# A change to a kernel

A Trainium2 kernel in raw Bass. Each change is traced through the code before it is run; then its result is given, and at the end why.

## The inputs

From the reference program:

~~~python
kernel_name = 'mk_conv_preact_d4_conv_nchw128_r2_f963cf'
~~~

The reference program's inputs, by name, type and shape:

~~~text
x: float32 [16, 64, 64, 64]
L0_conv_experts: float32 [4, 64, 64, 3, 3]
L0_conv_bias: float32 [4, 64]
L0_conv_w1: float32 [32, 64]
L0_conv_b1: float32 [32]
L0_conv_w2: float32 [4, 32]
L0_conv_b2: float32 [4]
L1_conv_w_d: float32 [64, 64, 9]
L1_conv_b_d: float32 [64]
L1_conv_w_u: float32 [64, 64, 9]
L1_conv_b_u: float32 [64]
L1_conv_w_r: float32 [64, 64, 9]
L1_conv_b_r: float32 [64]
L1_conv_w_l: float32 [64, 64, 9]
L1_conv_b_l: float32 [64]
L2_conv_qk_w: float32 [128, 64]
L2_conv_qk_b: float32 [128]
L2_conv_lepe_w: float32 [64, 1, 3, 3]
L2_conv_lepe_b: float32 [64]
L3_conv_w_d: float32 [64, 64, 9]
L3_conv_b_d: float32 [64]
L3_conv_w_u: float32 [64, 64, 9]
L3_conv_b_u: float32 [64]
L3_conv_w_r: float32 [64, 64, 9]
L3_conv_b_r: float32 [64]
L3_conv_w_l: float32 [64, 64, 9]
L3_conv_b_l: float32 [64]
~~~

## The kernel

This version passes the check below. Parts that the changes do not touch are left out, as marked.

~~~python
from contextlib import ExitStack
import concourse.bass as bass
from concourse import mybir
P = 128
B, C, H, W = 16, 64, 64, 64
HALF = 64
J = 32
GROUPS = 32
KTAPS = 9
NBLK = 5
NB = B // 2
PADJ = 2
# ... lines 13 to 21 left out
    def sem(name):
        taken.append(nc.alloc_semaphore(name=f"{tag}_{name}"))
        return taken[-1]
# ... lines 25 to 29 left out
def sweep_pair(nc, ctx, S, base, w_taps, biases, tag):
    def sb(name, shape, dt=F32):
        return ctx.enter_context(nc.sbuf_tensor(f"{tag}_{name}", shape, dt))
    sem = semaphores(nc, ctx, tag)
# ... lines 34 to 41 left out
    conv = [ctx.enter_context(nc.psum_tensor(f"{tag}_conv{p}", [P, 512], F32)) for p in range(2)]
# ... lines 43 to 54 left out
    def slots(p):
        return slice(base + p * NB, base + (p + 1) * NB)
# ... lines 57 to 64 left out
    with nc.Block() as block:
        @block.sync
        def _(sp):
            sp.wait_ge(w_zeroed, 1)
            for k in range(2):
                blocks = w_raw[:, k, :].rearrange("p (s o c) -> p s o c", s=NBLK, o=2)
                for pi in range(2):
                    for po in range(2):
# ... lines 73 to 75 left out
                        sp.dma_start(blocks[pi * HALF:(pi + 1) * HALF, s0:s1, po, :],
                                     w_taps[k][:, t0:t0 + 2 * (s1 - s0) - 1:2, :]).then_inc(w_loaded, 16)
        @block.gpsimd
        def _(pool):
            for k in range(2):
                for half in range(2):
                    pool.dma_start(bias[half * HALF:(half + 1) * HALF, k:k + 1],
# ... lines 83 to 129 left out
        def _(pe):
            pe.wait_ge(w_ready, 1)
            for k in range(2):
                with pe.Fori(0, STEPS) as i:
                    step = pe.snap(i + (k * STEPS + 1))
                    for p in range(2):
# ... lines 136 to 142 left out
                        for s in range(NBLK):
                            mm = nc.tensor.matmul(out, w_hi[:, k, s * P:(s + 1) * P], x_lo[p][:, s:s + J, :],
                                                  start=False, stop=(s == NBLK - 1))
                        mm.then_inc(conv_done[p], 1)
def relayout(nc, ctx, S, tag):
    MOVES = [[(0, 0, 0, J), (1, 0, 0, J), (0, 1, 0, J // 2)], [(0, 1, J // 2, J), (1, 1, 0, J)]]
    sem = semaphores(nc, ctx, tag)
    moved = [sem(f"moved_{e}") for e in ("dve", "act")]
    def quarter(b, pw, ph, h0, h1):
        src = S[pw * HALF:(pw + 1) * HALF, bass.ds(b + 1, 1), :, :].rearrange("p a (h q) w -> p (a q) h w", q=2)[:, ph, h0:h1]
        dst = S[ph * HALF:(ph + 1) * HALF, bass.ds(b, 1), :, :].rearrange("p a (w q) h -> p (a q) h w", q=2)[:, pw, h0:h1]
# ... lines 154 to 174 left out
WP = W + 2
# ... lines 176 to 184 left out
        self.eng, self.sem, self.count, self.offset = eng, sem, 0, 0
# ... lines 186 to 217 left out
def dyn_conv(nc, ctx, S, x_in, x1_out, experts, bias_k, w1, b1, w2, b2, group_avg):
    def sb(name, shape, dt=F32):
        return ctx.enter_context(nc.sbuf_tensor(f"dc_{name}", shape, dt))
    sem = semaphores(nc, ctx, "dc")
    raw = [sb(f"raw{u}", [P, J, W]) for u in range(PER)]
# ... lines 223 to 232 left out
    zeros = sb("zeros", [P, W])
# ... lines 234 to 246 left out
    conv = [ctx.enter_context(nc.psum_tensor(f"dc_conv{u}", [P, 512], F32)) for u in range(2)]
    tiny = ctx.enter_context(nc.psum_tensor("dc_tiny", [P, 512], F32))
# ... lines 249 to 260 left out
    RES, INP, BOTH = slice(0, 1), slice(1, 2), slice(0, 2)
    def chunk(t, q):
        return t[:, q * CB:(q + 1) * CB, :].rearrange("p i w -> p (i w)")
    def slot_move(n, u, parity, ph, pw):
        part = slice(ph * HALF, (ph + 1) * HALF)
        dst = S[pw * HALF:(pw + 1) * HALF, bass.ds(n + 1, 1), :, :].rearrange("p a (h q) w -> p (a q) h w", q=2)[:, ph]
        src = raw[u][part, :, :].rearrange("p i (w q) -> p q i w", q=2)[:, pw]
        return dst, src, affine[parity][part, 0, RES], affine[parity][part, 1, RES]
# ... lines 269 to 282 left out
    with nc.Block() as block:
        @block.sync
        def _(sp):
            def load(n, u):
                for half in range(2):
                    sp.dma_start(raw[u][half * HALF:(half + 1) * HALF, :, :],
# ... lines 289 to 307 left out
        def _(pool):
            pool.dma_start(avg[:, :], group_avg).then_inc(consts_in, 16)
            for half in range(2):
                pool.dma_start(w1s[half * HALF:(half + 1) * HALF, :], w1).then_inc(consts_in, 16)
                pool.dma_start(bks[half * HALF:(half + 1) * HALF, :], bias_k).then_inc(consts_in, 16)
# ... lines 313 to 319 left out
            def low(n, q):
                u = q % 2
                pool.wait_ge(hi_ready, n * CH + (q + 1))
                nc.gpsimd.tensor_tensor(xz_lo[u][:, :, :, 1:W + 1], xn[:, u, :, :, :],
                                        xz_hi[u][:, :, :, 1:W + 1].bitcast(F32), ALU.subtract).then_inc(lo_ready, 1)
# ... lines 325 to 336 left out
        def _(act):
            act.wait_ge(ex_zeroed, 1)
            for m, pi, po, kh in ((0, 0, 0, 1), (0, 0, 1, 0), (0, 1, 0, 2), (0, 1, 1, 1), (1, 0, 1, 2), (1, 1, 0, 0)):
                for k in range(KE):
                    act.dma_start(ex[pi * HALF:(pi + 1) * HALF, k, 3 * m:3 * m + 3, po * C:(po + 1) * C],
                                   experts[:, k, kh, :, :]).then_inc(ex_in, 16)
            def normalise(t, k, q):
                n, u, x = t * PER + k, q % 2, raw[k % PER]
                scale, shift = affine[(k + 1) % 2][:, 0, INP], affine[(k + 1) % 2][:, 1, INP]
                ev, od = slice(0, HALF), slice(HALF, P)
                act.wait_ge(affine_ready, n + 1)
                wait_from(act, lo_ready, n * CH + (q - 1))
                parts = [(slice(0, P), 0, 0, q * CB, CB), (ev, 1, 0, q * CB + 1, CB), (od, 1, 0, q * CB - 1, CB)]
# ... lines 350 to 355 left out
                for part, m, to, at, rows in parts:
                    nc.scalar.activation(xn[part, u, m, to:to + rows, :], x[part, at:at + rows, :], ACT.Identity,
                                         bias=shift[part, :], scale=scale[part, :]).then_inc(xn_ready, 1)
# ... lines 359 to 390 left out
        def _(pe):
# ... lines 392 to 400 left out
            def products_high(n, q, m):
# ... lines 402 to 407 left out
                for dw in range(3):
                    for j, w in enumerate((w_hi, w_lo)):
                        nc.tensor.matmul(conv[u][:, :], w[:, 3 * m + dw, :], xz_hi[u][:, m, :, dw:dw + W],
                                         start=(m == dw == j == 0), stop=False)
            def products_low(n, q):
                g, u = n * CH + q, q % 2
                pe.wait_ge(lo_ready, g + 1)
                for m in range(2):
                    for dw in range(3):
                        mm = nc.tensor.matmul(conv[u][:, :], w_hi[:, 3 * m + dw, :], xz_lo[u][:, m, :, dw:dw + W],
                                              start=False, stop=(m == 1 and dw == 2))
                mm.then_inc(conv_done, 1)
# ... lines 420 to 447 left out
        def _(dve):
# ... lines 449 to 508 left out
            def split_chunk(n, q):
# ... lines 510 to 512 left out
                nc.vector.tensor_copy(xz_hi[u][:, :, :, 1:W + 1], xn[:, u, :, :, :]).then_inc(hi_ready, 1)
# ... lines 514 to 541 left out
                group_var(n + 1, cols(n))
                residual(n * CH + 0, k % PER, 0)
                split_chunk(n, 2)
                residual(n * CH + 1, k % PER, 1)
                group_affine(n + 1, k % 2, cols(n))
                if not last:
                    gate_mean(k % 2)
                split_chunk(n, 3)
                if not first:
                    to_slot(n - 1, (k - 1) % PER, k % 2)
                if not last:
                    gate_hidden(n + 1)
                residual(n * CH + 2, k % PER, 2)
                if not last:
                    softmax_in(n + 1)
                    mixing_weights(n + 1)
                    mix(n + 1, 0)
                    mix(n + 1, 1)
                    split_chunk(n + 1, 0)
                    mix(n + 1, 2)
                    mix(n + 1, 3)
                    split_weights(n + 1)
            nc.vector.memset(ex[:, :, :, :], 0.0).then_inc(ex_zeroed, 1)
            for t in (*xz_hi, *xz_lo):
                nc.vector.memset(t[:, :, :, :].bitcast(F32), 0.0).then_inc(set_up, 1)
            nc.vector.memset(ones[:, :], 1.0).then_inc(set_up, 1)
            nc.vector.memset(zeros[:, :], 0.0)
            nc.vector.memset(three_halves, 1.5).then_inc(set_up, 1)
            nc.vector.memset(pause, 1.0).then_inc(set_up, 1)
            dve.wait_ge(set_up, 7)
            for q in range(CH):
                input_stats(0, 0, q)
            aggregate("input", 1)
            squares(INP)
            dve.wait_ge(consts_in, 8 * 16)
            group_var(0, INP)
            group_affine(0, 1, INP)
            gate_mean(1)
            gate_hidden(0)
            dve.wait_ge(ex_in, 6 * KE * 16)
            split_chunk(0, 0)
            softmax_in(0)
            mixing_weights(0)
            for k in range(KE):
                mix(0, k)
            split_weights(0)
            walk(dve, sample, chain, PER * PER_LOOP)
            residual(B * CH - 1, B % PER - 1, CH - 1)
            aggregate("result", 0)
            squares(RES)
            group_var(B + 1, RES)
            group_affine(B + 1, 0, RES)
            to_slot(B - 1, (B - 1) % PER, 0)
HEADS, HD = 8, 8
QR = 8
AT_LOOP = 42
PE_TAPS = [(1, 1), (0, 1), (2, 1), (0, 0)]
DVE_TAPS = [(1, 0), (1, 2), (0, 2), (2, 0), (2, 2)]
def attention(nc, ctx, S, x1, x2, x3, consts, cos_k, sin_k, cos_q, sin_q, wqk, bqk, lepe_w, lepe_b):
    def sb(name, shape, dt=F32):
        return ctx.enter_context(nc.sbuf_tensor(f"at_{name}", shape, dt))
    sem = semaphores(nc, ctx, "at")
    xr = sb("xr", [P, J, W])
    G = sb("G", [P, J, W])
    T = sb("T", [P, J + 2, C])
    res = sb("res", [P, C, J])
    kt = [sb(f"kt{u}", [P, 8, W]) for u in range(2)]
    ke = [sb(f"ke{u}", [P, 8, W]) for u in range(2)]
    kcs0 = sb("kcs0", [P, 8, 2, W])
    lepe = [kcs0[:, 4 * u:4 * u + 4, :, :].rearrange("p i s w -> p (i s) w") for u in range(2)]
    tab_k = sb("tab_k", [P, 2, J, J])
    tab_q = sb("tab_q", [P, 2, J])
    qer = sb("qer", [P, 2, 2, QR, C])
    qe, qr = ([qer[:, u, i, :, :] for u in range(2)] for i in range(2))
    kcs = [kcs0[:, :, :, :], qer[:, 1].rearrange("p s h c -> p (s h c)").rearrange("p (i s w) -> p i s w", i=8, s=2)]
    qs = sb("qs", [P, QR, C])
    rzx = qs
    rz = sb("rz", [P, QR * C // P, 2 * HEADS])
    cst = sb("cst", [P, 6, P])
    avg, ident, mask, rot1, rot2, same_j = (cst[:, i, :] for i in range(6))
    wq = sb("wq", [P, P])
    wk = sb("wk", [P, P])
    diag = sb("diag", [P, len(PE_TAPS), P])
    ab = sb("ab", [P, W])
    kvw = sb("kvw", [P, 2, P])
    km = sb("km", [P, 2 * HEADS])
    bk = sb("bk", [P, W])
    ones = sb("ones", [P, 1])
    small = sb("small", [P, 64])
    lw, lb, bq, ks = small[:, 0:9], small[:, 9:10], small[:, 10:11], small[:, 11:12]
    stat = [small[:, 16 + 4 * i:20 + 4 * i].rearrange("p (a b) -> p a b", a=2) for i in range(3)]
    mv, me, gs = stat
    sq, var, guess, sq_pool = (small[:, 28 + 2 * i:30 + 2 * i] for i in range(4))
    three_halves, pause = small[:, 40:42], small[:, 42:43]
    affine = small[:, 36:40].rearrange("p (b a) -> p b a", b=2)
    bn = sb("bn", [P, 2, 4, 6])
    bank = lambda name: ctx.enter_context(nc.psum_tensor(f"at_ps_{name}", [P, 512], F32))
    tk_ps = [bank("tk0"), bank("tk1")]
    q_ps, zb_ps, out0, out1, ab_ps, tiny = (bank(x) for x in ("q", "zb", "out0", "out1", "ab", "tiny"))
    out_ps = [out0, out1]
    zt_ps = zb_ps[:, 0:64].rearrange("p (t h) -> p t h", h=2 * HEADS)
    group_ps, ksp_ps, ks_ps = tiny[:, 0:4].rearrange("p (a b) -> p a b", a=2), zb_ps[:, 0:1], tiny[:, 16:17]
    rot_ps = [tiny[:, 64:128], tiny[:, 128:192]]
    consts_in, set_up = sem("consts_in"), sem("set_up")
    x1_in, x2_ready, x2_stored, res_in, x3_stored = sem("x1_in"), sem("x2_ready"), sem("x2_stored"), sem("res_in"), [sem(f"x3_stored{q}") for q in range(2)]
    g_ready, tr_done, t_ready, k_done = sem("g_ready"), sem("tr_done"), sem("t_ready"), sem("k_done")
    kt_ready, ke_ready, kr_ready, kk_ready, kc_ready, ks_ready = (sem(x) for x in ("kt_ready", "ke_ready", "kr_ready", "kk_ready", "kc_ready", "ks_ready"))
    kv_done, ab_ready, rot_done, kvw_ready = sem("kv_done"), sem("ab_ready"), sem("rot_done"), sem("kvw_ready")
    q_done, qe_ready, qr_ready, qq_ready, qc_ready, qs_ready = (sem(x) for x in ("q_done", "qe_ready", "qr_ready", "qq_ready", "qc_ready", "qs_ready"))
    z_done, rz_ready, rzx_ready, zb_done, qz_ready = sem("z_done"), sem("rz_ready"), sem("rzx_ready"), sem("zb_done"), sem("qz_ready")
    lepe_done, out_done, lepe_ready, taps_done = sem("lepe_done"), sem("out_done"), sem("lepe_ready"), sem("taps_done")
    lepe_begun = sem("lepe_begun")
    out_added, s_done, km_ready = sem("out_added"), sem("s_done"), sem("km_ready")
    me_ready, group_done, var_ready, rstd_ready, affine_ready = ([sem(f"{x}{i}") for i in range(2)] for x in ("me_ready", "group_done", "var_ready", "rstd_ready", "affine_ready"))
    dve_step, pool_step = sem("dve_step"), sem("pool_step")
    RES, INP = 0, 1
    lo, hi = slice(0, HALF), slice(HALF, P)
    def walk(eng, sample, chain=None, per_turn=0):
        sample(0)
        with eng.Fori(0, B - 2) as t:
            if chain:
                chain.turn(t, per_turn)
            sample(t + 1)
        if chain:
            chain.leave(B - 2)
        sample(B - 1)
    def pairs(ap):
        return ap.rearrange("p i (k e) -> p i k e", e=2)
    def table(which, b):
        return tab_k[:, which, b * 8:(b + 1) * 8, :].unsqueeze(3).to_broadcast([P, 8, J, 2])
    def angle(which, c):
        return tab_q[:, which, c * QR:(c + 1) * QR].unsqueeze(2).to_broadcast([P, QR, C])
    def bank_rows(ps):
        return ps[:, :].rearrange("p (h c) -> p h c", h=QR)
    def res_rows(c):
        return res[:, :, c * QR:(c + 1) * QR].rearrange("p c h -> p h c")
    def tap_views(t, c, out):
        kh, kw = t
        c0, c1 = (1 if kh == 0 else 0), (C - 1 if kh == 2 else C)
        return out[:, :, c0:c1], T[:, kw + c * QR:kw + (c + 1) * QR, c0 + kh - 1:c1 + kh - 1]
    def slot_move(m, g, pw):
        part = slice(g * HALF, (g + 1) * HALF)
        dst = S[pw * HALF:(pw + 1) * HALF, bass.ds(m * -1 + B, 1), :, g * 16:(g + 1) * 16].rearrange("p a h w -> p (a h) w")
        src = res[part, :, :].rearrange("p c (w q) -> p q c w", q=2)[:, pw]
        return dst, src, affine[part, 0, RES:RES + 1], affine[part, 1, RES:RES + 1]
    first = lambda m: isinstance(m, int) and m == 0
    last = lambda m: isinstance(m, int) and m == B - 1
    with nc.Block() as block:
        @block.sync
        def _(sp):
            def load_x1(m):
                sp.dma_start(xr[:, :, :].rearrange("p i w -> p (i w)"),
                             x1[bass.ds(m * -1 + (B - 1), 1), :, :].rearrange("a p f -> (a p) f")).then_inc(x1_in, 16)
            def halves(ap, m):
                return [ap[bass.ds(m * -1 + (B - 1), 1)].rearrange("a c h w -> (a c) h w")[:, :, g * J:(g + 1) * J] for g in range(2)]
            def store_x2(m):
                sp.wait_ge(x2_ready, m + 1)
                for half in range(2):
                    sp.dma_start(x2[bass.ds(m * -1 + (B - 1), 1)].rearrange("a c (i q) w -> (a c) q i w", q=2)[:, half],
                                 xr[half * HALF:(half + 1) * HALF, :, :]).then_inc(x2_stored, 16)
            load_x1(0)
            store_x2(0)
            def sample(m):
                before, after = m * 32, m + 1
                if not isinstance(m, int):
                    m = sp.snap(m)
                    before, after = sp.snap(m * 32), sp.snap(m + 1)
                if not last(m):
                    sp.wait_ge(g_ready, after)
                sp.wait_ge(x2_stored, before + 32)
                if not last(m):
                    load_x1(m + 1)
                if not first(m):
                    for q in range(2):
                        sp.wait_ge(x3_stored[q], before)
                    sp.wait_ge(s_done, before)
                for g, src in enumerate(halves(x2, m)):
                    sp.dma_start(res[g * HALF:(g + 1) * HALF, :, :], src).then_inc(res_in, 16)
                if not last(m):
                    store_x2(m + 1)
                sp.wait_ge(out_added, m * 4 + 4)
                for g in range(2):
                    for q in range(2):
                        dst = x3[bass.ds(m * -1 + (B - 1), 1), q * HALF:(q + 1) * HALF, :].rearrange(
                            "a p (i w) -> (a p) i w", i=J)[:, :, g * J:(g + 1) * J]
                        src = res[g * HALF:(g + 1) * HALF, :, :].rearrange("p (i q) w -> p q i w", q=2)[:, q]
                        sp.dma_start(dst, src).then_inc(x3_stored[q], 16)
            walk(sp, sample)
            for q in range(2):
                sp.wait_ge(x3_stored[q], 32 * B)
        @block.gpsimd
        def _(pool):
# ... lines 734 to 740 left out
            for g in range(2):
                part = slice(g * HALF, (g + 1) * HALF)
                pool.dma_start(wq[part, part], wqk[:, 0:W]).then_inc(consts_in, 16)
                pool.dma_start(wk[part, part], wqk[:, W:2 * W]).then_inc(consts_in, 16)
                pool.dma_start(bq[part, :], bqk[0:W].rearrange("(c a) -> c a", a=1)).then_inc(consts_in, 16)
                pool.dma_start(lw[part, :], lepe_w).then_inc(consts_in, 16)
                pool.dma_start(lb[part, :], lepe_b.rearrange("(c a) -> c a", a=1)).then_inc(consts_in, 16)
            pool.dma_start(bk[:, :], bqk[W:2 * W].rearrange("(a k) -> a k", a=1).to_broadcast([P, W])).then_inc(consts_in, 16)
            def rstd(kind, r):
                pool.wait_ge(var_ready[kind], r + 1)
                c = slice(kind, kind + 1)
# ... lines 752 to 760 left out
            def k_sin(m, b):
                pool.wait_ge(kk_ready, m * 4 + (b + 1))
                wait_from(pool, kv_done, m * 4 + (b - 1))
# ... lines 764 to 767 left out
                nc.gpsimd.tensor_tensor(pairs(kcs[b % 2][:, :, 1, :]), pairs(kt[b % 2][:, :, :]), table(1, b),
# ... lines 769 to 794 left out
        def _(act):
            def normalise(m):
                act.wait_ge(affine_ready[INP], m + 1)
                wait_from(act, kv_done, m * 4)
                nc.scalar.activation(G[:, :, :].rearrange("p (i g) w -> p g i w", g=2),
                                     xr[:, :, :].rearrange("p (g i) w -> p g i w", g=2), ACT.Identity, bias=affine[:, 1, INP:INP + 1],
                                     scale=affine[:, 0, INP:INP + 1]).then_inc(g_ready, 1)
            def q_exp(m, c):
                g = m * 4 + c
                act.wait_ge(q_done, g + 1)
                if c == 1:
                    act.wait_ge(kv_done, m * 4 + 4)
# ... lines 807 to 811 left out
                nc.scalar.activation(qr[c % 2][:, :, :], q, ACT.Relu, bias=bq).then_inc(qr_ready, 1)
            def expand(m, c):
                g = m * 4 + c
                act.wait_ge(rz_ready, g + 1)
                wait_from(act, out_done, g)
                nc.scalar.activation(rzx[:, :, :].rearrange("p (t h) (k e) -> p t h k e", h=2, e=HD),
                                     rz[:, :, :].rearrange("p t (h k) -> p t h k", h=2).unsqueeze(4).to_broadcast([P, 4, 2, HEADS, HD]),
                                     ACT.Identity).then_inc(rzx_ready, 1)
            def first_tap(m, c):
                if c == 0:
                    act.wait_ge(kv_done, m * 4 + 4)
                wait_from(act, out_added, m * 4 + (c - 1))
                t = DVE_TAPS[0]
                out, x = tap_views(t, c, lepe[c % 2])
                w = lw[:, 3 * t[0] + t[1]:3 * t[0] + t[1] + 1]
                nc.scalar.activation(out, x, ACT.Identity, bias=lb, scale=w).then_inc(lepe_begun, 1)
            def copy_turned(m, b):
                if b == 0:
                    wait_from(act, q_done, m * 4)
                    wait_from(act, lepe_done, m * 4)
                    wait_from(act, taps_done, m * 4)
                act.wait_ge(tr_done, m * 4 + (b + 1))
                nc.scalar.copy(T[:, 1 + 8 * b:9 + 8 * b, :], bank_rows(tk_ps[b % 2])).then_inc(t_ready, 1)
            def edges(m):
                act.wait_ge(t_ready, m * 6 + 4)
                nc.scalar.copy(T[hi, 0, :], T[lo, J, :]).then_inc(t_ready, 1)
                nc.scalar.copy(T[lo, J + 1, :], T[hi, 1, :]).then_inc(t_ready, 1)
            def k_exp(m, b):
                g = m * 4 + b
                act.wait_ge(kt_ready, g + 1)
                wait_from(act, kk_ready, g - 1)
                nc.scalar.activation(ke[b % 2][:, :, :], kt[b % 2][:, :, :], ACT.Exp).then_inc(ke_ready, 1)
                act.wait_ge(ke_ready, g + 1)
                nc.scalar.activation(kt[b % 2][:, :, :], kt[b % 2][:, :, :], ACT.Relu).then_inc(kr_ready, 1)
            def to_slot(m):
                act.wait_ge(affine_ready[RES], m + 1)
                for pw in range(2):
                    dst, src, scale, shift = slot_move(m, 1, pw)
                    nc.scalar.activation(dst, src, ACT.Identity, bias=shift, scale=scale).then_inc(s_done, 8)
            def sample(m):
                copy_turned(m, 0)
                copy_turned(m, 1)
                copy_turned(m, 2)
                copy_turned(m, 3)
                edges(m)
                k_exp(m, 0)
                k_exp(m, 1)
                k_exp(m, 2)
                k_exp(m, 3)
                if not first(m):
                    to_slot(m - 1)
                q_exp(m, 0)
                first_tap(m, 0)
                expand(m, 0)
                q_exp(m, 1)
                first_tap(m, 1)
                expand(m, 1)
                q_exp(m, 2)
                first_tap(m, 2)
                expand(m, 2)
                q_exp(m, 3)
                first_tap(m, 3)
                expand(m, 3)
                if not last(m):
                    normalise(m + 1)
            act.wait_ge(consts_in, 16 * 16)
            act.wait_ge(set_up, 6)
            normalise(0)
            walk(act, sample)
            to_slot(B - 1)
        @block.tensor
        def _(pe):
            def group(kind, r):
                pe.wait_ge(me_ready[kind], r + 1)
                nc.tensor.matmul(group_ps[:, kind, :], avg, me[:, kind, :], start=True, stop=True).then_inc(group_done[kind], 1)
            def kv(m, b):
                g = m * 4 + b
                pe.wait_ge(kc_ready, g + 1)
                pe.wait_ge(ks_ready, g + 1)
                for i in range(4):
                    nc.tensor.matmul(ksp_ps, kt[b % 2][:, 2 * i:2 * i + 2, :], ones[:, :],
                                     start=(b == 0 and i == 0), stop=(b == 3 and i == 3))
                for i in range(8):
                    mm = nc.tensor.matmul(ab_ps[:, 0:W], kcs[b % 2][:, i, :, :], G[:, b * 8 + i, :],
                                          start=(b == 0 and i == 0), stop=(b == 3 and i == 7))
                mm.then_inc(kv_done, 1)
            def q_chunk(m, c):
                g = m * 4 + c
                if c == 0:
                    pe.wait_ge(t_ready, m * 6 + 6)
                wait_from(pe, qr_ready, g)
                nc.tensor.matmul(q_ps[:, :], wq[:, :], T[:, 1 + c * QR:1 + (c + 1) * QR, :],
                                 start=True, stop=True).then_inc(q_done, 1)
            def tap(m, c, i):
                if i == 0:
                    wait_from(pe, lepe_ready, m * 4 + (c - 1))
                out, x = tap_views(PE_TAPS[i], c, bank_rows(out_ps[c % 2]))
                mm = nc.tensor.matmul(out, diag[:, i, :], x, start=(i == 0), stop=False)
                if i == len(PE_TAPS) - 1:
                    mm.then_inc(lepe_done, 1)
            def z_chunk(m, c):
                g = m * 4 + c
                if c == 0:
                    pe.wait_ge(km_ready, m + 1)
                pe.wait_ge(qq_ready, g + 1)
                wait_from(pe, rz_ready, g)
                tokens = qe[c % 2][:, :, :].rearrange("p (t h) c -> p t (h c)", h=2)
                for i in range(4):
                    mm = nc.tensor.matmul(zt_ps[:, i, :], tokens[:, i, :], km[:, :], start=True, stop=True)
                mm.then_inc(z_done, 1)
            def z_spread(m, c):
                g = m * 4 + c
                pe.wait_ge(rzx_ready, g + 1)
                wait_from(pe, qz_ready, g)
                for i in range(4):
                    mm = nc.tensor.transpose(zb_ps[:, i * P:(i + 1) * P], rzx[:, i * 2:i * 2 + 2, :], ident)
                mm.then_inc(zb_done, 1)
            def out_chunk(m, c):
                g = m * 4 + c
                if c == 0:
                    pe.wait_ge(kvw_ready, m * 2 + 2)
                pe.wait_ge(qc_ready, g + 1)
                pe.wait_ge(qs_ready, g + 1)
                nc.tensor.matmul(out_ps[c % 2][:, :], kvw[:, 0, :], qr[c % 2][:, :, :], start=False, stop=False)
                nc.tensor.matmul(out_ps[c % 2][:, :], kvw[:, 1, :], qs[:, :, :], start=False, stop=True).then_inc(out_done, 1)
            def turn_chunk(m, b):
                if b == 0:
                    pe.wait_ge(g_ready, m + 1)
                if b >= 2:
                    pe.wait_ge(t_ready, m * 6 + (b - 1))
                for i in range(4):
                    row = b * 8 + i * 2
                    mm = nc.tensor.transpose(tk_ps[b % 2][:, i * P:(i + 1) * P], G[:, row:row + 2, :], ident)
                mm.then_inc(tr_done, 1)
            def k_chunk(m, b):
                pe.wait_ge(t_ready, m * 6 + (3 + b if b < 2 else 4))
                if b >= 2:
                    pe.wait_ge(kt_ready, m * 4 + (b - 1))
                for i in range(4):
                    row = b * 8 + i * 2
                    mm = nc.tensor.matmul(tk_ps[b % 2][:, i * P:(i + 1) * P], T[:, 1 + row:3 + row, :], wk[:, :],
                                          start=True, stop=True)
                mm.then_inc(k_done, 1)
# ... lines 955 to 960 stand in the diff
                turn_chunk(m, 2)
                turn_chunk(m, 3)
                k_chunk(m, 0)
                k_chunk(m, 1)
                tap(m, 0, 0)
                q_chunk(m, 0)
                tap(m, 0, 1)
                tap(m, 0, 2)
                k_chunk(m, 2)
                kv(m, 0)
                k_chunk(m, 3)
                tap(m, 0, 3)
                if not first(m):
                    group(RES, m - 1)
                kv(m, 1)
                tap(m, 1, 0)
                tap(m, 1, 1)
                tap(m, 1, 2)
                kv(m, 2)
                kv(m, 3)
                rotate(m)
                z_chunk(m, 0)
                q_chunk(m, 1)
                z_spread(m, 0)
                tap(m, 1, 3)
                z_chunk(m, 1)
                out_chunk(m, 0)
                q_chunk(m, 2)
                z_spread(m, 1)
                tap(m, 2, 0)
                tap(m, 2, 1)
                tap(m, 2, 2)
                if not last(m):
                    group(INP, m + 1)
                tap(m, 2, 3)
                z_chunk(m, 2)
                out_chunk(m, 1)
                q_chunk(m, 3)
                tap(m, 3, 0)
                z_spread(m, 2)
                tap(m, 3, 1)
                tap(m, 3, 2)
                z_chunk(m, 3)
                out_chunk(m, 2)
                tap(m, 3, 3)
                z_spread(m, 3)
                if not last(m):
                    turn_chunk(m + 1, 0)
                    turn_chunk(m + 1, 1)
                out_chunk(m, 3)
            pe.wait_ge(consts_in, 16 * 16)
            pe.wait_ge(set_up, 6 + len(PE_TAPS))
            group(INP, 0)
            turn_chunk(0, 0)
            turn_chunk(0, 1)
            walk(pe, sample)
            group(RES, B - 1)
        @block.vector
        def _(dve):
            chain = Chain(dve, dve_step)
            marks = {}
            def part_stats(kind, x, q):
                nc.vector.bn_stats(bn[:, kind, q, :], x).then_inc(dve_step, 1)
                chain.count += 1
            def stats(kind):
                dve.wait_ge(dve_step, chain.offset + chain.count)
                c = slice(kind, kind + 1)
                chain.carry(pause)
                chain.step(nc.vector.bn_aggr(mv[:, kind, :], bn[:, kind, :, :]))
                chain.step(nc.vector.tensor_tensor(sq[:, c], mv[:, c, 0], mv[:, c, 0], ALU.mult))
                nc.vector.tensor_copy(me[:, c, 0], mv[:, c, 0])
                nc.vector.tensor_tensor(me[:, c, 1], sq[:, c], mv[:, c, 1], ALU.add).then_inc(me_ready[kind], 1)
            def group_var(kind, r):
                c = slice(kind, kind + 1)
                dve.wait_ge(group_done[kind], r + 1)
                chain.step(nc.vector.tensor_copy(gs[:, c, :], group_ps[:, c, :]))
                chain.step(nc.vector.tensor_tensor(sq[:, c], gs[:, c, 0], gs[:, c, 0], ALU.mult))
                chain.step(nc.vector.scalar_tensor_tensor(out=var[:, c], in0=gs[:, c, 1], scalar=GN_EPS, in1=sq[:, c],
                                                          op0=ALU.add, op1=ALU.subtract))
                rsqrt_guess(nc, chain, guess[:, c], sq[:, c], var[:, c]).then_inc(var_ready[kind], 1)
            def group_affine(kind, r):
                c = slice(kind, kind + 1)
# ... lines 1043 to 1053 left out
                part_stats(INP, xr[:, q * 8:(q + 1) * 8, :].rearrange("p i w -> p (i w)"), q)
            def result_stats(m, q):
                if q == 0:
                    dve.wait_ge(out_added, m * 4 + 4)
                part_stats(RES, res[:, q * 16:(q + 1) * 16, :].rearrange("p i w -> p (i w)"), q)
            def to_slot(m):
                group_affine(RES, m)
                dve.wait_ge(affine_ready[RES], m + 1)
                for pw in range(2):
                    dst, src, scale, shift = slot_move(m, 0, pw)
                    nc.vector.tensor_scalar(dst, src, scale, shift, ALU.mult, ALU.add).then_inc(s_done, 8)
            def k_bias(m, b):
                g = m * 4 + b
                dve.wait_ge(k_done, g + 1)
                wait_from(dve, kv_done, g - 1)
                nc.vector.tensor_tensor(kt[b % 2][:, :, :], tk_ps[b % 2][:, :].rearrange("p (i j) -> p i j", i=8),
                                        bk[:, :].unsqueeze(1).to_broadcast([P, 8, W]), ALU.add).then_inc(kt_ready, 1)
            def k_elu(m, b):
                g = m * 4 + b
                k = kt[b % 2]
                dve.wait_ge(kr_ready, g + 1)
                nc.vector.scalar_tensor_tensor(out=k[:, :, :], in0=ke[b % 2][:, :, :], scalar=1.0, in1=k[:, :, :],
                                               op0=ALU.min, op1=ALU.add).then_inc(kk_ready, 1)
            def k_cos(m, b):
                g = m * 4 + b
                k = kt[b % 2]
                dve.wait_ge(kk_ready, g + 1)
                wait_from(dve, kv_done, g - 1)
                if b == 0:
                    wait_from(dve, out_added, m * 4)
                if b == 1:
                    wait_from(dve, out_done, m * 4)
                nc.vector.tensor_tensor(pairs(kcs[b % 2][:, :, 0, :]), pairs(k[:, :, :]), table(0, b), ALU.mult).then_inc(kc_ready, 1)
            def q_elu(m, c):
                g = m * 4 + c
                q = qe[c % 2]
                dve.wait_ge(qr_ready, g + 1)
                nc.vector.scalar_tensor_tensor(out=q[:, :, :], in0=q[:, :, :], scalar=1.0, in1=qr[c % 2][:, :, :],
                                               op0=ALU.min, op1=ALU.add).then_inc(qq_ready, 1)
            def z_eps(m, c):
                dve.wait_ge(z_done, m * 4 + (c + 1))
                marks["z"] = chain.mark(nc.vector.tensor_scalar(rz[:, :, :], zt_ps, 1e-6, None, ALU.add))
            def z_inverse(m, c):
                chain.wait_for(marks["z"])
                nc.vector.reciprocal(rz[:, :, :], rz[:, :, :]).then_inc(rz_ready, 1)
            def q_scale(m, c):
                g = m * 4 + c
                q = qe[c % 2]
                dve.wait_ge(zb_done, g + 1)
                nc.vector.tensor_tensor(q[:, :, :], q[:, :, :], bank_rows(zb_ps), ALU.mult).then_inc(qz_ready, 1)
            def q_cos(m, c):
                g = m * 4 + c
                dve.wait_ge(qz_ready, g + 1)
                nc.vector.tensor_tensor(qr[c % 2][:, :, :], qe[c % 2][:, :, :], angle(0, c), ALU.mult).then_inc(qc_ready, 1)
            def tap(m, c, i):
                t = DVE_TAPS[i]
                out, x = tap_views(t, c, lepe[c % 2])
                w = lw[:, 3 * t[0] + t[1]:3 * t[0] + t[1] + 1]
                if i == 1:
                    dve.wait_ge(lepe_begun, m * 4 + (c + 1))
                else:
                    chain.wait_for(marks["tap"])
                done = nc.vector.scalar_tensor_tensor(out=out, in0=x, scalar=w, in1=out, op0=ALU.mult, op1=ALU.add)
                if i < len(DVE_TAPS) - 1:
                    marks["tap"] = chain.mark(done)
                else:
                    done.then_inc(taps_done, 1)
            def lepe_sum(m, c):
                g = m * 4 + c
                dve.wait_ge(taps_done, g + 1)
                dve.wait_ge(out_done, g + 1)
                nc.vector.tensor_tensor(lepe[c % 2], lepe[c % 2], bank_rows(out_ps[c % 2]), ALU.add).then_inc(lepe_ready, 1)
            def weights(m):
                dve.wait_ge(rot_done, m + 1)
                chain.step(nc.vector.tensor_copy(ks, ks_ps))
                nc.vector.tensor_scalar(km[:, :], mask[:, 0:P:HD], ks, None, ALU.mult).then_inc(km_ready, 1)
                for i in range(2):
                    nc.vector.tensor_tensor(kvw[:, i, :].rearrange("p (g e) -> p g e", g=2),
                                            rot_ps[i].unsqueeze(1).to_broadcast([P, 2, W]),
                                            mask.rearrange("p (g e) -> p g e", g=2), ALU.mult).then_inc(kvw_ready, 1)
            def kv_out(m):
                dve.wait_ge(kv_done, m * 4 + 4)
                chain.step(nc.vector.tensor_copy(ks, ksp_ps))
                nc.vector.tensor_copy(ab[:, :], ab_ps[:, 0:W]).then_inc(ab_ready, 1)
            def sample(m):
                if not first(m):
                    result_stats(m - 1, 0)
                k_bias(m, 0)
                k_elu(m, 0)
                k_bias(m, 1)
                k_cos(m, 0)
                if not first(m):
                    result_stats(m - 1, 1)
                k_elu(m, 1)
                k_cos(m, 1)
                if not first(m):
                    result_stats(m - 1, 2)
                    result_stats(m - 1, 3)
                    stats(RES)
                k_bias(m, 2)
                if not first(m):
                    group_var(RES, m - 1)
                k_elu(m, 2)
                k_bias(m, 3)
                k_cos(m, 2)
                k_elu(m, 3)
                k_cos(m, 3)
                if not last(m):
                    add_x1(m + 1)
                if not first(m):
                    to_slot(m - 1)
                kv_out(m)
                weights(m)
                q_elu(m, 0)
                if not last(m):
                    input_stats(m + 1, 0)
                tap(m, 0, 1)
                if not last(m):
                    input_stats(m + 1, 1)
                z_eps(m, 0)
                z_inverse(m, 0)
                tap(m, 0, 2)
                tap(m, 0, 3)
                tap(m, 0, 4)
                q_scale(m, 0)
                q_elu(m, 1)
                tap(m, 1, 1)
                q_cos(m, 0)
                z_eps(m, 1)
                z_inverse(m, 1)
                tap(m, 1, 2)
                lepe_sum(m, 0)
                tap(m, 1, 3)
                tap(m, 1, 4)
                if not last(m):
                    input_stats(m + 1, 2)
                    input_stats(m + 1, 3)
                    stats(INP)
                q_scale(m, 1)
                q_elu(m, 2)
                q_cos(m, 1)
                tap(m, 2, 1)
                tap(m, 2, 2)
                if not last(m):
                    group_var(INP, m + 1)
                z_eps(m, 2)
                z_inverse(m, 2)
                lepe_sum(m, 1)
                tap(m, 2, 3)
                tap(m, 2, 4)
                q_scale(m, 2)
                q_elu(m, 3)
                q_cos(m, 2)
                tap(m, 3, 1)
                z_eps(m, 3)
                tap(m, 3, 2)
                z_inverse(m, 3)
                lepe_sum(m, 2)
                if not last(m):
                    group_affine(INP, m + 1)
                tap(m, 3, 3)
                tap(m, 3, 4)
                q_scale(m, 3)
                q_cos(m, 3)
                lepe_sum(m, 3)
            nc.vector.memset(wq[:, :], 0.0).then_inc(set_up, 1)
            nc.vector.memset(wk[:, :], 0.0).then_inc(set_up, 1)
# ... lines 1221 to 1240 left out
def attention_constants():
    import numpy as np
    p = np.arange(P)
    j, g = p % HALF, p // HALF
    avg = (j[:, None] // 2 == j[None] // 2) * 0.25
    ident = np.eye(P)
    mask = (g[:, None] == g[None]) * (j[:, None] // HD == j[None] // HD) / float(H * W)
    rot1, rot2 = np.zeros((P, P)), np.zeros((P, P))
    for d in range(W):
        for out in (d, d + HALF):
# ... lines 1251 to 1253 left out
            rot1[HALF + other, out] = -1 if even else 1
            rot2[other, out] = 1 if even else -1
            rot2[HALF + d, out] = 1
    same_j = j[:, None] == j[None]
    mats = np.stack([avg, ident, mask, rot1, rot2, same_j], 1).astype(np.float32)
    theta = (1.0 / np.float32(10000.0) ** (np.arange(W // 2, dtype=np.float32) / np.float32(W // 2))).astype(np.float32)
# ... lines 1260 to 1274 left out
def final_sum(nc, ctx, S, x3, out, x3_buf, loaded):
    out_buf = [ctx.enter_context(nc.sbuf_tensor(f"fs_out{u}", [P, J, W], F32)) for u in range(BUFS)]
    sem = semaphores(nc, ctx, "fs")
# ... lines 1278 to 1287 left out
    def part_sum(which, eng, n, u, half, parity):
        rows = slice(half * 16, half * 16 + 16)
        src, dst = slice(parity * HALF, (parity + 1) * HALF), slice(half * HALF, (half + 1) * HALF)
# ... lines 1291 to 1294 left out
    with nc.Block() as block:
# ... lines 1296 to 1306 left out
        def _(act):
            with act.Fori(0, B // BUFS) as t:
                for u in range(BUFS):
# ... lines 1310 to 1313 left out
                    for half in range(2):
                        act.dma_start(out[bass.ds(n, 1), :, half * J:(half + 1) * J, :].rearrange("a c h w -> (a c) (h w)"),
                                      out_buf[u][half * HALF:(half + 1) * HALF, :, :].rearrange("p h w -> p (h w)")
# ... lines 1317 to 1335 left out
def build(nc, a, out):
    x1 = nc.dram_tensor("x1_scratch", [B, P, J * W], F32, kind="Internal").ap()
    x2 = nc.dram_tensor("x2_scratch", [B, C, H, W], F32, kind="Internal").ap()
    x3 = nc.dram_tensor("x3_scratch", [B, P, J * W], F32, kind="Internal").ap()
    with ExitStack() as whole:
# ... lines 1341 to 1357 left out
        x3_buf = [whole.enter_context(nc.sbuf_tensor(f"x3_buf{u}", [P, J, W], F32)) for u in range(BUFS)]
# ... lines 1359 to 1363 left out
def lay_out(inputs):
    import numpy as np
    a = {k: np.asarray(v) for k, v in inputs.items()}
    a["x"] = a["x"].reshape(B, C, J, 2, W)
# ... lines 1368 to 1377 left out
def kernel(**inputs):
# ... lines 1379 to 1383 left out
    out = nc.dram_tensor("out", [B, C, H, W], F32, kind="ExternalOutput").ap()
# ... lines 1385 to 1387 left out
~~~

## The check

Each version is built for the chip and then run in the instruction-level simulator with its race detector on. The run must end, and the outputs must be finite and agree with the reference within bounds. A version can fail by a data race, a semaphore race, a deadlock, NaN or inf, wrong values, a read of memory that it has not written, or a refusal by the build. The simulator fills memory that was never written with NaN and refuses most reads of bytes that still belong to an earlier tile. The race detector takes semaphore waits and drains, with what follows from them, as order. Queue order serves between TensorE's matmuls and transposes, except in the row-tile case below; on another engine it does not order a compute instruction's write after an earlier compute instruction's read, whatever the distance. It also counts as data races, when nothing orders them, two engines on one PSUM bank and 32-partition quadrant, reads included; two matmuls from different row tiles of one tiling mode into one bank and quadrant; and two Pool instructions in which different Q7 cores both read or both write the same 16 partitions, the cores being counted from each operand's start partition. A wait on an engine's compute instruction covers its earlier compute instructions. Most reads of SBUF or PSUM bytes last written under another tensor's name are refused, padding included.

## Change 1, to the kernel above

~~~diff
--- before.py
+++ after.py
@@ -955,6 +955,9 @@
             def rotate(m):
                 pe.wait_ge(ab_ready, m + 1)
                 nc.tensor.matmul(rot_ps[0], rot1, ab[:, :], start=True, stop=True)
+                for a in range(2):
+                    for g in range(2):
+                        nc.tensor.matmul(rot_ps[0][a*64:(a+1)*64, :], rot2[g*64:(g+1)*64, 0:64], ab[g*64:(g+1)*64, :], start=True, stop=True)
                 nc.tensor.matmul(rot_ps[1], rot2, ab[:, :], start=True, stop=True)
                 nc.tensor.matmul(ks_ps, same_j, ks, start=True, stop=True).then_inc(rot_done, 1)
             def sample(m):
~~~

### Trace

1. The diff has one hunk, in `rotate(m)` on TensorE. Between the `rot_ps[0]` matmul with `rot1` and the `rot_ps[1]` matmul with `rot2`, it adds four matmuls over `a, g` in {0,1}. Each writes `rot_ps[0][a*64:(a+1)*64, :]`, which is columns 64:128 of bank `tiny`. The stationary operand is `rot2[g*64:(g+1)*64, 0:64]` and the moving operand is `ab[g*64:(g+1)*64, :]`. All carry `start=True, stop=True`. No semaphore, buffer, pool or allocation changes.

2. Shapes and legality. `rot2` is `cst[:, 4, :]`, [128,128] F32, so its slice is [64,64] with K=64 and M=64. `ab = sb("ab", [P, W])` with W=64, so its slice is [64,64] with the same K=64 and N=64. The output is 64 partitions by 64 columns: 256 bytes inside one 2 KiB bank. Row starts are 0 and 64, and output starts are 0 and 64. The Trainium skill's TensorE page takes the row tile from the operands' start partition and the column tile from the output's, at 0/32/64/96, so tile positions (64g, 64a) are legal. The build has no visible reason to refuse.

3. Are the operands written before the first read? `pe.wait_ge(ab_ready, m + 1)` stands above the new lines. `ab_ready` is incremented by `nc.vector.tensor_copy(ab[:, :], ab_ps[:, 0:W])`, which fills all 128 partitions. `rot2` is covered by `pe.wait_ge(consts_in, 16 * 16)` before `walk`, and the old `rot_ps[1]` matmul already reads all of it. No unwritten bytes are read.

4. Could another engine be on bank `tiny` during the new writes? VectorE reads it in `group_var` (`group_ps`) and in `weights` (`ks_ps`, `rot_ps`). In `sample(m)` on VectorE, `group_var(RES, m - 1)` precedes `kv_out(m)`, whose `ab_ready` increment therefore covers it. `weights(m)` starts with `dve.wait_ge(rot_done, m + 1)`, and `rot_done` sits on the `ks_ps` matmul, later than all four new ones. For m=1, `ab_ready >= 2` comes after `weights(0)` in VectorE's stream. `group_var(INP, m + 1)` reads after `group(INP, m + 1)`, and it too precedes the next `ab_ready`. No clash with VectorE arises for m=0, a middle m, or m=15.

5. Does order hold among the new matmuls themselves? The loop for m=0 gives:
   - a=0, g=0: rows 0..63, output partitions 0..63, tile (0,0).
   - a=0, g=1: rows 64..127, output partitions 0..63, tile (64,0).
   - a=1, g=0: rows 0..63, output partitions 64..127, tile (0,64).
   - a=1, g=1: rows 64..127, output partitions 64..127, tile (64,64).

   The first two share the bank `tiny`, quadrants 0 and 1, and even the same bytes (columns 64:128), yet come from different row tiles of one 64×64 mode. The last two do the same in quadrants 2 and 3.

6. What would order tile (0,0) against tile (64,0)? Queue order is the only candidate, since the loop body has no `then_inc` and no `wait_ge`. The check's terms exclude it across row tiles of one tiling mode in one bank and quadrant. The skill's PSUM page also says different row tiles may not access one PSUM bank at the same time and that software must keep them apart; two such writes into one bank and quadrant raise the collision error. The suspicion therefore stands: an unordered pair of writes in one bank and quadrant, present at the first `rotate(0)` and in all 16 samples.

7. Values, separately. With `start=True` on both g trips, g=1 overwrites g=0, and both overwrite the `rot1` product. The last write is `rot2[64:128, 0:64].T @ ab[64:128]`. By `rot2[HALF + d, out] = 1` that block holds the identity, so `rot_ps[0]` ends as the lower half of `ab`, not the rotated combination. `weights(m)` then puts it into `kvw[:, 0, :]`, and `out_chunk` uses it. Wrong output would follow if the run went on, so there are two faults here.

8. Other neighbours. `first_mm` on the new matmuls clears bits in `tiny`, but every group there is a single `start=True, stop=True` matmul, so no open accumulation is broken. No semaphore counts change, so no wait starves.

9. Weighing. The row-tile conflict is certain on every schedule, and it is met at the second added matmul, well before any output can be compared. The wrong `rot_ps[0]` contents rank second. The forecast is a data race reported on bank `tiny` between the g=0 and g=1 matmuls.

Verdict before the run: it fails with a data race (chance of passing: 2 in 100).

### Result

The version failed with a data race.

~~~text
PsumBankConflict: PSUM bank conflict (core 0): PE WRITE(at_ps_tiny) and the earlier PE WRITE(at_ps_tiny) both use PSUM bank 7, partitions 0-31, and nothing orders them: the earlier instruction is PE instruction #8853 and engine PE is only synchronized with PE instructions through #8851. PSUM collision: two Tensor Engine matmuls from different row tiles (stationary operands at SBUF partitions 0 and 64, tiling mode 64x64) write the same PSUM bank quadrant (partitions 0-63 and 0-63) without ordering. The PE array runs different row tiles of one tiling mode concurrently; on trn2 this is NRT error 1004 (PSUM_COLLISION) at 4 or more fp32 columns per matmul and silently wrong sums at 1-2 columns.
Prior Instruction I-4558 :  PE Matmult out=[dt.float32@at_ps_tiny_set+64:[[512, 64], [1, 64]]] in=[dt.float32@at_ab_set:[[64, 64], [1, 64]], dt.float32@at_cst_set+512:[[768, 64], [1, 64]]] start_tensor_calc=True stop_tensor_calc=True tile_size=(64, 64) tile_position=(0, 0) 
Current Instruction I-4559 :  PE Matmult out=[dt.float32@at_ps_tiny_set+64:[[512, 64], [1, 64]]] in=[dt.float32@at_ab_set+4096:[[64, 64], [1, 64]], dt.float32@at_cst_set+49664:[[768, 64], [1, 64]]] start_tensor_calc=True stop_tensor_calc=True tile_size=(64, 64) tile_position=(64, 0) 
~~~

## Trying a fix

Steps 5 and 6 found it: I-4558 is tile (0,0), I-4559 tile (64,0), both on `at_ps_tiny`, bank 7, from the added loop. The row halves need a semaphore between them. Step 7's overwrite needs `rot1` blocks accumulated over `g`, which replace the whole product.

~~~diff
--- before.py
+++ after.py
@@ -652,4 +652,5 @@
     lepe_done, out_done, lepe_ready, taps_done = sem("lepe_done"), sem("out_done"), sem("lepe_ready"), sem("taps_done")
     lepe_begun = sem("lepe_begun")
+    rot_half = sem("rot_half")
     out_added, s_done, km_ready = sem("out_added"), sem("s_done"), sem("km_ready")
     me_ready, group_done, var_ready, rstd_ready, affine_ready = ([sem(f"{x}{i}") for i in range(2)] for x in ("me_ready", "group_done", "var_ready", "rstd_ready", "affine_ready"))
@@ -955,8 +956,11 @@
             def rotate(m):
                 pe.wait_ge(ab_ready, m + 1)
-                nc.tensor.matmul(rot_ps[0], rot1, ab[:, :], start=True, stop=True)
-                for a in range(2):
-                    for g in range(2):
-                        nc.tensor.matmul(rot_ps[0][a*64:(a+1)*64, :], rot2[g*64:(g+1)*64, 0:64], ab[g*64:(g+1)*64, :], start=True, stop=True)
+                for g in range(2):
+                    if g == 1:
+                        pe.wait_ge(rot_half, m + 1)
+                    for a in range(2):
+                        mm = nc.tensor.matmul(rot_ps[0][a*64:(a+1)*64, :], rot1[g*64:(g+1)*64, a*64:(a+1)*64], ab[g*64:(g+1)*64, :], start=(g == 0), stop=(g == 1))
+                    if g == 0:
+                        mm.then_inc(rot_half, 1)
                 nc.tensor.matmul(rot_ps[1], rot2, ab[:, :], start=True, stop=True)
                 nc.tensor.matmul(ks_ps, same_j, ks, start=True, stop=True).then_inc(rot_done, 1)
~~~

Both g=0 tiles finish before a g=1 tile starts, and `rot_done`, `weights` and `ab_ready` order the next sample. Each `start=True` clears only its own two quadrants, so both halves accumulate to `rot1.T @ ab`. `rot_half` rises once per sample, matching `m + 1`. The remaining risks are one more semaphore, whose helper is partly left out, and two groups open in one bank on disjoint quadrants; both look small. Chance of passing: 88 in 100.

The patched version passed the check.

The run confirms that one `rot_half` wait per sample orders the row halves, and that the accumulated `rot1` blocks give values within bounds; it was not run on a chip. The patch cures the fault. It gives up overlap between the row tiles, the change's `rot2` blocks and the whole `rot1` product. The wait also holds the a=0, g=1 tile for the a=1, g=0 tile, which uses other quadrants. The semaphore and the new operands were not tested apart.

## Why change 1 failed

The deciding rule is in the stated check: queue order does not serve between matmuls from different row tiles of one tiling mode into one bank and quadrant. The Trainium skill's PSUM page says the same of the hardware and leaves the synchronization to software. Before the change, the `rot1` and `rot2` matmuls contracted over all 128 partitions, so no two row tiles met there. A chip would be harmed too: the page gives error 1004 from 4 fp32 columns upward, and these matmuls write 64.

The trace in hindsight. The forecast was right, by the real cause. Steps 5 and 6 decide it and hold, and step 9 placed the fault at the right matmul. Step 4 leaves the first `group_var(INP, 0)` call to left-out lines, and step 7 rests partly on the left-out lines that define `other`. The overwritten `rot_ps[0]` of step 7 is a second fault by the code, never run alone because the conflict came first; the patched version lacks it, since it accumulates `rot1` blocks over `g`. The result also settles step 2: the build accepted these operands.

To carry over. When a change splits a matmul's contraction into partition ranges, compare the stationary operands' start partitions with the output's bank and quadrants: different row tiles of one tiling mode writing the same bank and quadrant need explicit ordering, because TensorE queue order does not provide it. Then check that the parts accumulate instead of overwriting each other.
